# A change to a kernel

A Trainium2 kernel in raw Bass. Each change is traced through the code before it is run; then its result is given, and at the end why.

## The inputs

The reference program's inputs, by name, type and shape:

~~~text
x: float32 [4, 256, 256]
ctx_1024: float32 [4, 256, 128]
fside_BxSx2_0: float32 [4, 256, 2]
g_xattn: float32 [2]
g_ffn: float32 [2]
L0_xattn_in_proj_w: float32 [256, 128]
L0_xattn_conv_w: float32 [256, 1, 4]
L0_xattn_conv_b: float32 [256]
L0_xattn_x_proj_w: float32 [40, 256]
L0_xattn_dt_proj_w: float32 [256, 8]
L0_xattn_dt_proj_b: float32 [256]
L0_xattn_A_log: float32 [256, 16]
L0_xattn_D: float32 [256]
L0_ffn_gate_w: float32 [8, 256]
L0_ffn_gate_proj: float32 [8, 176, 256]
L0_ffn_up_proj: float32 [8, 176, 256]
L0_ffn_down_proj: float32 [8, 256, 176]
L1_xattn_Wq: float32 [256, 256]
L1_xattn_Wkv: float32 [128, 512]
L1_xattn_Wout: float32 [256, 256]
L1_xattn_bout: float32 [256]
L1_ffn_W_gate: float32 [16, 256]
L1_ffn_W_qkv: float32 [768, 256]
~~~

## The kernel

This version passes the check below. Parts that the changes do not touch are left out, as marked.

~~~python
from contextlib import ExitStack
import concourse.bass as bass
from concourse import mybir
F32 = mybir.dt.float32
BF16 = mybir.dt.bfloat16
I32 = mybir.dt.int32
ALU = mybir.AluOpType
ACT = mybir.ActivationFunctionType
AX = mybir.AxisListType
P = 128
B, L, C = 4, 256, 256
T = B * L // P
NT = B * L
# ... lines 14 to 18 left out
H1, D1 = 32, 8
H2, D2 = 16, 16
# ... lines 21 to 27 left out
RING = 4
BCR = 3
UNITS = 2 * B
# ... lines 31 to 34 left out
LAG = 2
# ... lines 36 to 39 left out
def flamingo_program(nc, d, out):
    ctx = ExitStack()
    with ctx:
        def sb(name, shape, dt=F32):
            return ctx.enter_context(nc.sbuf_tensor(name, shape, dt))
        sems = {}
        def S(name):
            if name not in sems:
                sems[name] = ctx.enter_context(nc.semaphore(name))
            return sems[name]
        x = sb("x", [P, T, C])
        xn = sb("xn", [P, T, C])
        xnT = sb("xnT", [P, 2, NT])
# ... lines 53 to 67 left out
        ident = sb("ident", [P, P])
# ... lines 69 to 86 left out
        va2 = sb("va2", [P, T, 32])
# ... lines 88 to 94 left out
        def at(o, shape, dt=F32, rows=P, row0=0):
# ... lines 96 to 110 left out
        WEIGHTS = DBU + 2048
# ... lines 112 to 139 left out
        parts = sb("parts", [P, 3, 2, NT], BF16)
# ... lines 141 to 149 left out
        PAIR = 2 * 16 * 256 // 2
        slot_at = [BCAT, PAIR, WEIGHTS, 0]
        assert BCAT + PAIR <= WEIGHTS
        Pb = [at(WEIGHTS + PAIR + 1024 * n, [4 * 256]) for n in range(4)]
# ... lines 154 to 169 left out
        mx = sb("mx", [P, 2, 2, 16])
# ... lines 171 to 174 left out
        mrow = sb("mrow", [48, 2, 256], BF16)
        rec = sb("rec", [P, T, 16])
        kt = [xn[:, 4 * h:4 * h + 4, :].rearrange("p t c -> p (t c)")[:, 0:4 * 147]
              .rearrange("p (t r) -> p t r", t=4) for h in range(2)]
        kb = sb("kb", [P, T, D2], BF16)
        qr, osb, attn = k1T, k2T, xn
# ... lines 181 to 190 left out
        psum = ctx.enter_context(nc.psum_tensor("psum", [P, 8, 512], F32))
        def bank(i, n=1):
            return psum[:, i:i + n, :].rearrange("p a b -> p (a b)")
# ... lines 194 to 198 left out
        def batch_of(u):
# ... lines 200 to 209 stand in the diff
            return 6 + (NF * q + NF - 1) % 2
# ... lines 211 to 219 left out
        def _(sp):
# ... lines 221 to 305 left out
            def load_k(u):
                k, b = 16 * half_of(u), batch_of(u)
                sp.dma_start(ks[u % RING][0:ROWS1, :, :],
                             kd.rearrange("h c a e t -> (c a e) h t")[:, k:k + 16, L * b:L * b + L])\
                  .then_inc(S(f"k_slot{u % RING}"), 16)
            def load_q(u):
                k, b = 16 * half_of(u), batch_of(u)
                for c in range(3):
                    sp.dma_start(qs[u % RING][24 * c:24 * c + 24, :, :],
                                 qd.rearrange("h a e t -> (a e) h t")[:, k:k + 16, L * b:L * b + L])\
                      .then_inc(S(f"q_slot{u % RING}"), 16)
# ... lines 317 to 319 left out
            def store_q(half, k):
                for c in range(3):
                    sp.wait_ge(S(f"q_parts{k}"), 3 * half + c + 1)
                    sp.dma_start(qd[16 * k:16 * k + 16, c, :, 512 * half:512 * half + 512],
# ... lines 324 to 330 stand in the diff
            sp.wait_ge(S("prod_ready"), SCANS)
# ... lines 332 to 351 left out
            load_q(3)
# ... lines 353 to 360 stand in the diff
                        store_q(1, 0)
                    load_q(u + LAG)
                    if u == LAG:
# ... lines 364 to 366 left out
            def store_q2(half):
                for k in range(2):
                    for c, name in enumerate(("q2_high", "q2_mid", "q2_low")):
                        sp.wait_ge(S(name), 2 * half + k + 1)
                        sp.dma_start(q2d[8 * k:8 * k + 8, c, :, 512 * half:512 * half + 512],
                                     parts[:, c, k, 512 * half:512 * half + 512]).then_inc(S("q2_stored"), 16)
                sp.wait_ge(S("q2_stored"), 96 * (half + 1))
            def load_q2(b):
                rows_of = q2d.rearrange("h a e t -> (a e) h t")[:, :, L * b:L * b + L]
                for r, n in ((0, 48), (48, 48), (96, 32)):
# ... lines 377 to 397 stand in the diff
            sp.wait_ge(S("stored"), 16 * (T // 2))
        @block.tensor
        def _(pe):
# ... lines 401 to 496 left out
            def turn_half(half, k, at, ready="xn2", turned="n2_turned"):
                for t in range(4 * half, 4 * half + 4):
                    if k == 0 and ready:
                        pe.wait_ge(S(ready), t + 1)
                    m = pe.transpose(psum[:, at, P * (t % 4):P * (t % 4) + P], xn[:, t, P * k:P * k + P], ident[:, :])
                m.then_inc(S(turned), 1)
# ... lines 503 to 525 left out
            def down(q, t):
                if t == 0:
                    pe.wait_ge(S("gu_done"), NF * (q + 1))
                for f in range(NF):
# ... lines 530 to 538 left out
                    m = pe.matmul(psum[:, down_bank(q), C * t:C * t + C],
                                  hid[:, f, L * (q % 2) + P * t:L * (q % 2) + P * t + P], downT[:, f, :],
# ... lines 541 to 567 stand in the diff
                                  xnT[:, kk, 512 * half:512 * half + 512], start=(kk == 0), stop=(kk == 1))
# ... lines 569 to 579 stand in the diff
# ... lines 580 to 618 left out
# ... lines 619 to 676 stand in the diff
                    for k in range(2):
                        pe.matmul(dst, xnT[:, k, P * t:P * t + P], wout[:, k, :], start=(k == 0), stop=False)
                    m = pe.matmul(dst, onesr[:, :], bout[:, :], start=False, stop=True)
                m.then_inc(S("proj1"), 1)
            def gate_logits(half, at):
                for t in range(4 * half, 4 * half + 4):
                    for k in range(2):
                        m = pe.matmul(psum[:, at, H2 * (t % 4):H2 * (t % 4) + H2], xnT[:, k, P * t:P * t + P],
                                      wg16[:, k, :], start=(k == 0), stop=(k == 1))
                m.then_inc(S("gate_logit"), 1)
            def q2_half(half, k, at):
                for kk in range(2):
                    m = pe.matmul(bank(at), wqkv[:, kk, P * k:P * k + P], xnT[:, kk, 512 * half:512 * half + 512],
                                  start=(kk == 0), stop=(kk == 1))
                m.then_inc(S("q2_proj"), 1)
            def keys_values(t, at):
                for kk in range(2):
                    m = pe.matmul(bank(at), xnT[:, kk, P * t:P * t + P], wqkv[:, kk, C:3 * C],
                                  start=(kk == 0), stop=(kk == 1))
                m.then_inc(S("kv_proj"), 1)
            def turn_keys(half, at):
                pe.wait_ge(S("kt_ready"), half + 1)
                for t in range(4):
# ... lines 700 to 740 stand in the diff
                        pe.wait_ge(S("n2_out"), 4)
                    if job > 2:
                        pe.wait_ge(S("q_out"), 4 + job - 2)
# ... lines 744 to 747 left out
            def probs1(u, g, kt, at):
                for j in range(4):
                    m = pe.matmul(psum[:, at + j // 2, 256 * (j % 2):256 * (j % 2) + 256],
                                  ks[u % RING][0:ROWS1 + 3, 4 * g + j, P * kt:P * kt + P],
                                  qs[u % RING][0:ROWS1 + 3, 4 * g + j, :], start=True, stop=True)
                return m
# ... lines 754 to 801 stand in the diff
                for j in range(2):
                    h = 4 * g + 2 * jj + j
# ... lines 804 to 808 left out
            def probs2(b, g, kt, at):
                q0 = P * kt
                n = 256 - q0
                for jj in range(2):
# ... lines 813 to 816 left out
                    pe.matmul(o, kx2[:, L * b + q0:L * b + q0 + P], qx2[b][:, h:h + 2, q0:256],
                              start=False, stop=False, skip_group_check=True)
# ... lines 819 to 825 stand in the diff
            def done(ins, c):
                ins.then_inc(S(f"q_parts{k}"), 1)
                eng.wait_ge(S(f"q_parts{k}"), count + c + 1)
            if n == 0:
                eng.wait_ge(S("k_stored"), 288)
                eng.wait_ge(S("q_out"), 4 * half + 2 * k + 2)
# ... lines 832 to 849 left out
        def _(act):
# ... lines 851 to 855 left out
            def rstd_half(half, n=2):
                hs = slice(4 * half, 4 * half + 4)
                act.wait_ge(S(f"mv{n}"), half + 1)
                link(act.activation(lnv[:, hs], mv[:, hs, 1], ACT.Ln, bias=consts[:, 0:1]))
                act.activation(rstd[:, hs], lnv[:, hs], ACT.Exp, scale=-0.5).then_inc(S(f"rstd{n}"), 1)
            def turned_out(half, k, at):
                act.wait_ge(S("n2_turned"), 2 * half + k + 1)
                act.activation(xnT[:, k, 512 * half:512 * half + 512], bank(at), ACT.Copy).then_inc(S("n2_out"), 1)
            def q_out(half, n, k, at):
                act.wait_ge(S("q_proj"), 4 * half + 2 * k + n + 1)
                if half == n == k == 0:
# ... lines 867 to 877 stand in the diff
# ... lines 878 to 1099 left out
            for f in range(NF):
# ... lines 1101 to 1104 left out
                    second_weight(3)
# ... lines 1106 to 1147 stand in the diff
                act.activation(gt[:, hs, :], gt[:, hs, :], ACT.Exp).then_inc(S("gexp"), 1)
            def keys_out(half, at):
                act.wait_ge(S("ks_turned"), half + 1)
# ... lines 1151 to 1178 stand in the diff
            def link(ins):
# ... lines 1180 to 1260 left out
            for i in range(1, SCANS):
# ... lines 1262 to 1266 left out
                if q >= 0:
                    for f in weighed.get(p, ()):
# ... lines 1269 to 1279 stand in the diff
                    pool.tensor_copy(o[:, :, 0:16], mb[:, :, :])
                    link(pool.tensor_tensor(mr[:, :, :], mr[:, :, :], mb[:, :, :], ALU.subtract))
# ... lines 1282 to 1302 stand in the diff
                pool.tensor_copy(parts[:, 1, k, hs], qr[:, k, hs]).then_inc(S("q2_mid"), 1)
                pool.wait_ge(S("q2_mid"), 2 * half + k + 1)
                pool.tensor_tensor(parts[:, 2, k, hs], qr[:, k, hs], parts[:, 1, k, hs], ALU.subtract)\
# ... lines 1306 to 1315 stand in the diff
            def link(ins):
# ... lines 1317 to 1394 left out
                v.scalar_tensor_tensor(xs, bank(down_bank(q)), tg[:, 2:3], xs, ALU.mult, ALU.add).then_inc(S("x2"), 1)
            def residual(n, turned, banks, gate, name, t0=0):
                for c in range(n):
                    v.wait_ge(S(turned), t0 // 2 + c + 1)
                    xs = x[:, t0 + 2 * c:t0 + 2 * c + 2, :].rearrange("p a b -> p (a b)")
                    v.scalar_tensor_tensor(xs, bank(banks[c]), tg[:, gate:gate + 1], xs, ALU.mult, ALU.add)\
                     .then_inc(S(name), 1)
# ... lines 1402 to 1412 left out
            def half_stats(half, n=2, t0=0):
                for t in range(max(4 * half, t0), 4 * half + 4):
                    last = tile_stats(t, n)
                link(last)
                for t in range(4 * half, 4 * half + 4):
                    last = v.bn_aggr(mv[:, t, :], stats[:, t, :])
                last.then_inc(S(f"mv{n}"), 1)
            def half_apply(half, n=2):
                v.wait_ge(S(f"rstd{n}"), half + 1)
# ... lines 1422 to 1437 stand in the diff
                hs = slice(2 * q, 2 * q + 2)
# ... lines 1439 to 1516 left out
            for f in range(NF):
# ... lines 1518 to 1522 left out
                if f == 2:
                    for t in (4, 5):
# ... lines 1525 to 1556 stand in the diff
                v.tensor_copy(gl[:, hs, :], psum[:, at, 0:4 * H2].rearrange("p (t e) -> p t e", t=4))\
                 .then_inc(S("gl_read"), 1)
                v.wait_ge(S("gl_read"), half + 1)
# ... lines 1560 to 1562 left out
            def best_weight(half):
                hs = slice(4 * half, 4 * half + 4)
# ... lines 1565 to 1577 stand in the diff
                g4 = kvp[:, t % 2, :].rearrange("p (s h e) -> p s h e", s=2, h=H2)
                v.wait_ge(S("kv_proj"), t + 1)
                v.tensor_tensor(g4, bank(at).rearrange("p (s h e) -> p s h e", s=2, h=H2),
                                gi[:, t, :].unsqueeze(1).unsqueeze(3).to_broadcast([P, 2, H2, D2]), ALU.mult)\
                 .then_inc(S("kv_read"), 1)
                v.wait_ge(S("kv_read"), t + 1)
# ... lines 1584 to 1587 left out
            def key_stack(half):
# ... lines 1589 to 1591 left out
                for c in range(3):
# ... lines 1593 to 1597 left out
                    for a in range(3):
                        r = D2 * (3 * c + a)
                        v.tensor_copy(kt[half][:, :, r:r + D2], src)
# ... lines 1601 to 1665 stand in the diff
    import concourse.bacc as bacc
# ... lines 1667 to 1738 left out
~~~

## The check

Each version is built for the chip and then run in the instruction-level simulator with its race detector on. The run must end, and the outputs must be finite and agree with the reference within bounds. A version can fail by a data race, a semaphore race, a deadlock, NaN or inf, wrong values, a read of memory that it has not written, or a refusal by the build. The simulator fills memory that was never written with NaN and refuses most reads of bytes that still belong to an earlier tile.

## Change 1, to the kernel above

~~~diff
--- before.py
+++ after.py
@@ -200,10 +200,29 @@
             return 2 * (u // 4) + u % 2
         def half_of(u):
             return u // 2 % 2
-        def m_loaded(tag, u):
-            return 48 * (u // RING + 1 if tag == "1" else UNITS // RING + 1)
+        def m_loaded(u):
+            return 48 * (u // RING + 1)
         ctx_jobs_of = {2: (0,), 3: (1,), 4: (2, 3), 5: (4, 5), 6: (6, 7), 7: (8, 9)}
         unit_after = {1: 2, 2: 3, 4: 4, 5: 5, 7: 6, 8: 7}
+        maxima_at = {(v, i): range(16 * v + 2 * i, 16 * v + 2 * i + 2) for v in range(LAG, UNITS) for i in range(8)}
+        for v, s, i0, counts in ((8, 9, 1, (2, 3, 3, 3, 3, 2)), (9, 10, 0, (2,) * 8), (10, 12, 2, (4,) * 4),
+                                 (11, 13, 0, (6, 4, 4, 2))):
+            for c in range(len(counts)):
+                n = 16 * v + sum(counts[:c])
+                maxima_at[s, i0 + c] = range(n, n + counts[c])
+        prob_of = {s: s - LAG for s in range(LAG, UNITS + LAG)}
+        prob_of.update({11: 8, 12: 9, 13: 10, 14: 11})
+        turn_at = {(v + 1, 1): v for v in range(1, UNITS)}
+        turn_at.update({(10, 1): 8, (11, 1): 9, (12, 7): 10, (13, 6): 11})
+        STEPS = range(LAG, 16)
+        def value_at(s, i):
+            if i == 0:
+                return 4 * prob_of[s - 1] + 3 if s - 1 in prob_of else None
+            return 4 * prob_of[s] + i // 2 - 1 if i % 2 == 0 and s in prob_of else None
+        def half_at(s):
+            return 0 if s < 8 else 1
+        def side_place(s, i):
+            return (0, 8 * (s - 8) + i) if s < 11 else (1, 8 * (s - 11) + i - 1)
         def y_bank(q):
             return 4 + q % 2
         def down_bank(q):
@@ -324,7 +343,7 @@
                                  parts[:, c, k, 512 * half:512 * half + 512]).then_inc(S("q_stored"), 16)
                 sp.wait_ge(S("q_stored"), 48 * (2 * half + k + 1))
             def load_m(u):
-                sp.wait_ge(S("m_copied1"), u + 1)
+                sp.wait_ge(S("m_copied"), u + 1)
                 for c in range(3):
                     sp.dma_start(qs[u % RING][ROWS1 + c:ROWS1 + 1 + c, :, :], mrow[16 * c:16 * c + 16, u % 2, :])\
                       .then_inc(S(f"m_slot{u % RING}"), 16)
@@ -353,8 +372,8 @@
             load_m(1)
             for u in range(LAG, UNITS):
                 if u + LAG < UNITS:
-                    sp.wait_ge(S("lt1"), 8 * (u - LAG + 1))
-                    sp.wait_ge(S("logit1"), 16 * (u - LAG + 1))
+                    sp.wait_ge(S("lt"), 8 * (u - LAG + 1))
+                    sp.wait_ge(S("logit"), 16 * (u - LAG + 1))
                     load_k(u + LAG)
                     if u == LAG:
                         load_m(u)
@@ -377,21 +396,17 @@
                     sp.dma_start(qs2[b][r:r + n, :, :], rows_of[0:n]).then_inc(S(f"q_slot{b}"), 16)
                 sp.dma_start(qx2[b][0:16, :, :], rows_of[32:48]).then_inc(S(f"q_slot{b}"), 16)
             def load_m2(b):
-                sp.wait_ge(S("m_copied2"), b + 1)
+                sp.wait_ge(S("m_copied"), UNITS + b + 1)
                 for c in range(3):
                     sp.dma_start(qx2[b][16 + c:17 + c, :, :], mrow[16 * c:16 * c + 16, b % 2, :])\
                       .then_inc(S(f"m_slot{b}"), 16)
-            store_q2(0)
-            for b in range(2):
-                sp.wait_ge(S("lt1"), 8 * (b + RING + 1))
-                load_q2(b)
-            load_m2(0)
-            store_q2(1)
-            for b in range(2, B):
-                sp.wait_ge(S("lt1"), 8 * (b + RING + 1))
-                load_q2(b)
-            for b in range(1, B):
-                load_m2(b)
+            for half in range(2):
+                store_q2(half)
+                for b in (2 * half, 2 * half + 1):
+                    sp.wait_ge(S("lt"), 8 * (b + RING + 1))
+                    load_q2(b)
+                for b in (2 * half, 2 * half + 1):
+                    load_m2(b)
             for t in range(T // 2):
                 sp.wait_ge(S("fin_ready"), t + 1)
                 sp.dma_start(ot[:, 2 * t:2 * t + 2, :], x[:, 2 * t:2 * t + 2, :]).then_inc(S("stored"), 16)
@@ -541,27 +556,29 @@
                                   start=(f == 0), stop=(f == NF - 1))
                 if t:
                     m.then_inc(S("down"), 1)
-            def some_maxima(tag, maxima, s, i, jj, at=0):
-                n = 16 * s + 2 * i + jj
+            def maxima(n):
+                u, i, jj = n // 16, n % 16 // 2, n % 2
+                if n % 16 == 0:
+                    (ready1(u) if u < UNITS else ready2(u - UNITS))
                 if n >= 2:
-                    pe.wait_ge(S("max" + tag), n - 1)
-                maxima(s, i, jj, at).then_inc(S("logit" + tag), 1)
+                    pe.wait_ge(S("max"), n - 1)
+                (maxima1(u, i, jj) if u < UNITS else maxima2(u - UNITS, i, jj)).then_inc(S("logit"), 1)
             def ready1(u):
                 pe.wait_ge(S(f"k_slot{u % RING}"), 16 + 16 * (u // RING + 1))
                 pe.wait_ge(S(f"q_slot{u % RING}"), 48 * (u // RING + 1))
-            def maxima1(u, i, jj, at):
+            def maxima1(u, i, jj):
                 qt, g = i // 4, i % 4
                 for j in range(2):
                     h = 4 * g + 2 * jj + j
-                    m = pe.matmul(psum[:, at + jj, 256 * j:256 * j + 256],
+                    m = pe.matmul(psum[:, jj, 256 * j:256 * j + 256],
                                   qs[u % RING][0:ROWS1, h, P * qt:P * qt + P],
                                   ks[u % RING][0:ROWS1, h, :], start=True, stop=True)
                 return m
-            def turn_m(u, at, tag="1"):
-                pe.wait_ge(S("m_parts" + tag), u + 1)
+            def turn_m(u, at):
+                pe.wait_ge(S("m_parts"), u + 1)
                 for qt in range(2):
                     m = pe.transpose(psum[0:48, at, P * qt:P * qt + P], m3[:, u % 2, qt, :], ident[:, :])
-                m.then_inc(S("m_turned" + tag), 1)
+                m.then_inc(S("m_turned"), 1)
             def q_half(half, n, k, at):
                 for kk in range(2):
                     m = pe.matmul(bank(at), (wq1, wq2)[n][:, kk, P * k:P * k + P],
@@ -569,11 +586,8 @@
                 m.then_inc(S("q_proj"), 1)
             def early_maxima(n):
                 if n == 0:
-                    ready1(0)
                     pe.wait_ge(S("q_out"), 4)
-                if n == 16:
-                    ready1(1)
-                some_maxima("1", maxima1, n // 16, n % 16 // 2, n % 2)
+                maxima(n)
             pe.wait_ge(S("ld_moe"), 64)
             pe.wait_ge(S("ld_down"), 16)
             for q in range(3):
@@ -619,58 +633,43 @@
             for t in range(2):
                 down(3, t)
             pe.wait_ge(S("ld_heads"), 32)
-            def attention(tag, units, first, slots_ready, maxima, probs, values, side):
-                for s in range(first, units + LAG + 1):
-                    for i in range(8):
-                        if s < units:
-                            if i == 0:
-                                slots_ready(s)
-                            some_maxima(tag, maxima, s, i, 0)
-                        if i == 1 and 1 <= s <= units:
-                            if s > LAG + 1:
-                                pe.wait_ge(S("o_norm" + tag), 2 * (s - LAG - 1))
-                            if tag == "1" and s == LAG + 1:
-                                pe.wait_ge(S("q_out"), 8)
-                            if tag == "1" and s == LAG:
-                                pe.wait_ge(S("x2"), 4)
-                            turn_m(s - 1, 7, tag)
-                        u = s - LAG
-                        if 0 <= u < units:
-                            n = 8 * u + i
-                            if i == 0:
-                                pe.wait_ge(S(f"m_slot{u % RING}"), m_loaded(tag, u))
-                            if n >= 2:
-                                pe.wait_ge(S("prob" + tag), n - 1)
-                            probs(u, i // 2, i % 2, 2 + 2 * (i % 2)).then_inc(S("lt" + tag), 1)
-                        if s < units:
-                            some_maxima(tag, maxima, s, i, 1)
-                        if i % 2 == 0:
-                            G = 4 * u + i // 2 - 1
-                            if 0 <= G < 4 * units:
-                                pe.wait_ge(S("prob" + tag), 2 * G + 2)
-                                if G:
-                                    pe.wait_ge(S("o_copied" + tag), G)
-                                for kt in range(2):
-                                    q0 = P * kt if tag == "2" else 0
-                                    for j in range(4):
-                                        m = pe.matmul(psum[32 * j:32 * j + 32, 6, q0:256], values(G, kt, j),
-                                                      Pb[2 * (G % 2) + kt][:, (256 - q0) * j:(256 - q0) * (j + 1)],
-                                                      start=(kt == 0), stop=(kt == 1), skip_group_check=True,
-                                                      tile_position=(0, 32 * j))
-                                m.then_inc(S("o_sum" + tag), 1)
-                        if i in (2, 4) and 0 <= u - 1 < units:
-                            qt = i // 2 - 1
-                            pe.wait_ge(S("o_copied" + tag), 4 * u)
-                            pe.wait_ge(S("m_copied" + tag), min(s, units))
-                            if qt or u >= 2:
-                                pe.wait_ge(S("o_norm" + tag), 2 * (u - 1) + qt)
-                            for g in range(4):
-                                m = pe.transpose(psum[:, 7, P * g:P * g + P],
-                                                 osb[:, (u - 1) % 2, 256 * g + P * qt:256 * g + P * qt + P],
-                                                 ident[:, :])
-                            m.then_inc(S("o_turned" + tag), 1)
-                        if side:
-                            side(s, i)
+            def weighed_values(G):
+                u = G // 4
+                pe.wait_ge(S("prob"), 2 * G + 2)
+                if G:
+                    pe.wait_ge(S("o_copied"), G)
+                for kt in range(2):
+                    q0 = P * kt if u >= UNITS else 0
+                    for j in range(4):
+                        v = values1(G, kt, j) if u < UNITS else va2[:, 2 * (u - UNITS) + kt, :]
+                        m = pe.matmul(psum[32 * j:32 * j + 32, 6, q0:256], v,
+                                      Pb[2 * (G % 2) + kt][:, (256 - q0) * j:(256 - q0) * (j + 1)],
+                                      start=(kt == 0), stop=(kt == 1), skip_group_check=True,
+                                      tile_position=(0, 32 * j))
+                m.then_inc(S("o_sum"), 1)
+            def turn_values(s, u, qt):
+                pe.wait_ge(S("o_copied"), 4 * u + 4)
+                pe.wait_ge(S("m_copied"), {9: 8, 10: 9, 12: 10, 13: 11, 14: 12, 15: 12}.get(s, s))
+                if u or qt:
+                    pe.wait_ge(S("o_norm"), 2 * u + qt)
+                for g in range(4):
+                    m = pe.transpose(psum[:, 7, P * g:P * g + P], osb[:, u % 2, 256 * g + P * qt:256 * g + P * qt + P],
+                                     ident[:, :])
+                m.then_inc(S("o_turned"), 1)
+            def turn_maxima(s, u):
+                if s == LAG:
+                    pe.wait_ge(S("x2"), 4)
+                elif s == LAG + 1:
+                    pe.wait_ge(S("q_out"), 8)
+                else:
+                    pe.wait_ge(S("o_norm"), {10: 14, 11: 16, 12: 18, 13: 20}.get(s, 2 * (s - LAG - 1)))
+                if s == 7:
+                    pe.wait_ge(S("a_out0"), 2)
+                if s == 8:
+                    pe.wait_ge(S("x3"), 2)
+                if s == 11:
+                    pe.wait_ge(S("a_out1"), 2)
+                turn_m(u, 7)
             def project(half, c, at):
                 for t in range(4 * half + 2 * c, 4 * half + 2 * c + 2):
                     dst = psum[:, at, C * (t % 2):C * (t % 2) + C]
@@ -700,41 +699,53 @@
                     pe.transpose(psum[:, at, P * t:P * t + P], kt[half][:, t, 0:P], ident[:, :])
                     m = pe.transpose(psum[0:19, at + 1, P * t:P * t + P], kt[half][:, t, P:P + 19], ident[:, :])
                 m.then_inc(S("ks_turned"), 1)
-            def side1(s, i):
-                j = 8 * (s - UNITS) + i
-                if j in (-3, -2):
-                    if j == -3:
-                        pe.wait_ge(S("o_norm1"), 2 * (UNITS - 3))
-                    else:
-                        pe.wait_ge(S("a_out0"), 1)
-                    turn_half(0, j + 3, 7, None, "a_turned")
-                if j == 0:
-                    pe.wait_ge(S("max1"), 16 * UNITS)
+            def side(s, i):
+                half, p = side_place(s, i)
+                if (s, i) in ((6, 6), (10, 6)):
+                    pe.wait_ge(S("o_norm"), 8 * (half_at(s) + 1))
+                    turn_half(half_at(s), 0, 7, None, "a_turned")
+                if (s, i) in ((6, 7), (10, 7)):
+                    pe.wait_ge(S(f"a_out{half_at(s)}"), 1)
+                    turn_half(half_at(s), 1, 7, None, "a_turned")
+                if (s, i) == (7, 6):
+                    pe.wait_ge(S("o_norm"), 10)
                     pe.wait_ge(S("a_out0"), 2)
+                    project(0, 0, 7)
+                if (s, i) == (7, 7):
+                    pe.wait_ge(S("x3"), 1)
+                    project(0, 1, 7)
+                if (s, i) == (11, 0):
+                    pe.wait_ge(S("max"), 16 * 10)
+                    pe.wait_ge(S("a_out1"), 2)
                     for c in range(2):
-                        project(0, c, c)
-                if j == 6:
-                    pe.wait_ge(S("x3"), 2)
+                        project(1, c, c)
+                if p == 2:
+                    pe.wait_ge(S("max"), 16 * (UNITS + 2 * half))
+                    pe.wait_ge(S("x3"), 2 * half + 2)
                     for k in range(2):
-                        turn_half(0, k, k, "xn3", "n3_turned")
-                if j == 7:
-                    pe.wait_ge(S("n3_out0"), 2)
-                    gate_logits(0, 1)
-                    q2_half(0, 0, 0)
-                if j == 8:
-                    pe.wait_ge(S("gl_read"), 1)
-                    q2_half(0, 1, 1)
-                if 9 <= j < 13:
-                    t = j - 9
-                    if t < 2:
-                        pe.wait_ge(S("q2_read"), t + 1)
-                    else:
-                        pe.wait_ge(S("kv_read"), t - 1)
-                    keys_values(t, t % 2)
+                        turn_half(half, k, k, "xn3", "n3_turned")
+                if p == 3:
+                    pe.wait_ge(S(f"n3_out{half}"), 2)
+                    gate_logits(half, 1)
+                    q2_half(half, 0, 0)
+                if p == 4:
+                    pe.wait_ge(S("gl_read"), half + 1)
+                    q2_half(half, 1, 1)
+                if p == 5:
+                    for n in range(2):
+                        pe.wait_ge(S("q2_read"), 2 * half + n + 1)
+                        keys_values(4 * half + n, n)
+                if p == 6:
+                    for n in range(2):
+                        pe.wait_ge(S("kv_read"), 4 * half + n + 1)
+                        keys_values(4 * half + n + 2, n)
+                if p == 8:
+                    pe.wait_ge(S("kv_read"), 4 * half + 4)
+                    turn_keys(half, 0)
                 job = 8 * (s - LAG) + i - 3
                 if 0 <= job < 6:
                     if job == 0:
-                        pe.wait_ge(S("m_copied1"), 2)
+                        pe.wait_ge(S("m_copied"), 2)
                     if job == 1:
                         pe.wait_ge(S("n2_out"), 3)
                     if job == 2:
@@ -754,48 +765,10 @@
             def values1(G, kt, j):
                 h = (2 * batch_of(G // 4) + kt) * H1 + 16 * half_of(G // 4) + 4 * (G % 4) + j
                 return vflat[:, V1 * h:V1 * h + 32]
-            attention("1", UNITS, LAG, ready1, maxima1, probs1,
-                      values1,
-                      side1)
-            pe.wait_ge(S("kv_read"), 4)
-            turn_keys(0, 0)
-            pe.wait_ge(S("o_norm1"), 2 * UNITS)
-            pe.wait_ge(S("prob1"), 8 * UNITS)
-            for k in range(2):
-                turn_half(1, k, 2 + k, None, "a_turned")
-            def side2(s, i):
-                j = 8 * s + i
-                if j == 1:
-                    pe.wait_ge(S("a_out1"), 2)
-                    for c in range(2):
-                        project(1, c, 2 + c)
-                if j == 6:
-                    for k in range(2):
-                        turn_half(1, k, 4 + k, "xn3", "n3_turned")
-                if j == 7:
-                    pe.wait_ge(S("n3_out1"), 2)
-                    pe.wait_ge(S("x3"), 4)
-                    gate_logits(1, 2)
-                    q2_half(1, 0, 3)
-                if j == 8:
-                    q2_half(1, 1, 4)
-                if 9 <= j < 13:
-                    t = j - 5
-                    if t == 5:
-                        pe.wait_ge(S("gl_read"), 2)
-                    if t > 5:
-                        pe.wait_ge(S("kv_read"), t - 1)
-                    keys_values(t, 5 - 3 * (t % 2))
-                if j == 14:
-                    pe.wait_ge(S("q2_read"), 4)
-                    turn_keys(1, 3)
-                if j == 15:
-                    pe.wait_ge(S("ks_out"), 4)
-                    pe.wait_ge(S("kv_read"), T)
             def ready2(b):
                 pe.wait_ge(S("ks_out"), 2 * (b // 2) + 2)
                 pe.wait_ge(S(f"q_slot{b}"), 48 * (UNITS // RING) + 64)
-            def maxima2(b, i, jj, at):
+            def maxima2(b, i, jj):
                 qt, g = i // 4, i % 4
                 n = P * (qt + 1)
                 o = psum[:, jj, 0:2 * n]
@@ -819,7 +792,32 @@
                     m = pe.matmul(o.rearrange("p (j k) -> p j k", j=2)[:, :, 0:P], identb[:, :], maskB[:, :, 0:P],
                                   start=False, stop=True, skip_group_check=True)
                 return m
-            attention("2", B, 0, ready2, maxima2, probs2, lambda G, kt, j: va2[:, 2 * (G // 4) + kt, :], side2)
+            for s in STEPS:
+                now = prob_of.get(s)
+                for i in range(8):
+                    turns = maxima_at.get((s, i), ())
+                    for n in turns[:(len(turns) + 1) // 2]:
+                        maxima(n)
+                    if (s, i) in turn_at:
+                        turn_maxima(s, turn_at[s, i])
+                    if now is not None:
+                        n = 8 * now + i
+                        if i == 0:
+                            pe.wait_ge(S(f"m_slot{now % RING}"), m_loaded(now))
+                        if n >= 2:
+                            pe.wait_ge(S("prob"), n - 1)
+                        if now < UNITS:
+                            m = probs1(now, i // 2, i % 2, 2 + 2 * (i % 2))
+                        else:
+                            m = probs2(now - UNITS, i // 2, i % 2, 2 + 2 * (i % 2))
+                        m.then_inc(S("lt"), 1)
+                    for n in turns[(len(turns) + 1) // 2:]:
+                        maxima(n)
+                    if value_at(s, i) is not None:
+                        weighed_values(value_at(s, i))
+                    if i in (2, 4) and s - 1 in prob_of:
+                        turn_values(s, prob_of[s - 1], i // 2 - 1)
+                    side(s, i)
         def rotate_step(eng, step, half, k, n):
             hs = slice(512 * half, 512 * half + 512)
             q, p2, count = qr[:, k, hs], tmpq_of[half][:, k, :], 3 * half
@@ -867,11 +865,11 @@
                     act.wait_ge(S("k_parts"), 6)
                 dst = tmpq_of[half][:, k, :] if n else qr[:, k, 512 * half:512 * half + 512]
                 act.activation(dst, bank(at), ACT.Copy).then_inc(S("q_out"), 1)
-            def m_out(u, tag, at):
-                act.wait_ge(S("m_turned" + tag), u + 1)
+            def m_out(u, at):
+                act.wait_ge(S("m_turned"), u + 1)
                 if u >= 2:
-                    act.wait_ge(S(f"m_slot{(u - 2) % RING}"), m_loaded(tag, u - 2))
-                act.activation(mrow[:, u % 2, :], psum[0:48, at, 0:256], ACT.Copy).then_inc(S("m_copied" + tag), 1)
+                    act.wait_ge(S(f"m_slot{(u - 2) % RING}"), m_loaded(u - 2))
+                act.activation(mrow[:, u % 2, :], psum[0:48, at, 0:256], ACT.Copy).then_inc(S("m_copied"), 1)
             def load(dst, name, s):
                 act.dma_start(dst, d[name]).then_inc(S(s), 16)
             load(convw, "convw", "ld_conv")
@@ -1106,42 +1104,8 @@
                 if f < 2:
                     q_out(0, f, 1, 2 + f)
             act.preload_act_table_set(LN_EXP)
-            m_out(0, "1", 5)
+            m_out(0, 5)
             rstd_half(1)
-            def attention(tag, units, first, scale, side):
-                for s in range(first, units + LAG + 1):
-                    u = s - LAG
-                    for i in range(8):
-                        if i == 1 and 1 <= s <= units:
-                            m_out(s - 1, tag, 7)
-                        if 0 <= u < units:
-                            n, g, kt = 8 * u + i, 4 * u + i // 2, i % 2
-                            act.wait_ge(S("lt" + tag), n + 1)
-                            if g >= 2:
-                                act.wait_ge(S("o_sum" + tag), g - 1)
-                            w2n = 512 - 256 * kt if tag == "2" else 512
-                            act.activation(Pb[2 * (g % 2) + kt][:, 0:2 * w2n].rearrange("p (a b) -> p a b", a=2),
-                                           psum[:, 2 + 2 * kt:4 + 2 * kt, 0:w2n], ACT.Exp, scale=scale)\
-                               .then_inc(S("prob" + tag), 1)
-                        G = 4 * u + i // 2 - 1
-                        if i % 2 == 0 and 0 <= G < 4 * units:
-                            act.wait_ge(S("o_sum" + tag), G + 1)
-                            if G >= 8 and G % 4 == 0:
-                                act.wait_ge(S("o_turned" + tag), 2 * (G // 4 - 1))
-                            act.activation(osb[:, G // 4 % 2, 256 * (G % 4):256 * (G % 4) + 256], psum[:, 6, 0:256],
-                                           ACT.Copy).then_inc(S("o_copied" + tag), 1)
-                        side(s, i)
-            def side1(s, i):
-                job = 8 * (s - LAG) + i - 3
-                if 0 <= job < 2:
-                    turned_out(1, job, 7)
-                if 2 <= job < 6:
-                    q_out(1, job % 2, (job - 2) // 2, 7)
-                j = 8 * (s - UNITS) + i
-                if j == 4:
-                    rstd_half(0, 3)
-                if j == 8:
-                    gate_exp(0)
             def gate_exp(half):
                 act.wait_ge(S("gdiff"), half + 1)
                 hs = slice(4 * half, 4 * half + 4)
@@ -1151,28 +1115,57 @@
                 hs = slice(512 * half, 512 * half + 512)
                 act.activation(ks2[:, hs], bank(at), ACT.Copy).then_inc(S("ks_out"), 1)
                 act.activation(kx2[:, hs], psum[0:19, at + 1, :], ACT.Copy).then_inc(S("ks_out"), 1)
-            def half_out(turned, at, done):
-                for k in range(2):
-                    act.wait_ge(S(turned), k + 3)
-                    act.activation(xnT[:, k, 512:1024], bank(at + k), ACT.Copy).then_inc(S(done), 1)
-            def side2(s, i):
-                j = 8 * s + i
-                if j == 4:
-                    rstd_half(1, 3)
-                if j == 6:
-                    half_out("n3_turned", 4, "n3_out1")
-                if j in (7, 8):
-                    k = j - 7
-                    act.wait_ge(S("q2_proj"), k + 3)
-                    act.activation(parts[:, 0, k, 512:1024], bank(3 + k), ACT.Copy).then_inc(S("q2_high"), 1)
-                if j == 8:
-                    gate_exp(1)
-                if j == 14:
-                    keys_out(1, 3)
-            attention("1", UNITS, LAG, float(D1) ** -0.5, side1)
-            keys_out(0, 0)
-            half_out("a_turned", 2, "a_out1")
-            attention("2", B, 0, float(D2) ** -0.5, side2)
+            def half_out(half, k, at, turned, done):
+                act.wait_ge(S(turned), 2 * half + k + 1)
+                act.activation(xnT[:, k, 512 * half:512 * half + 512], bank(at), ACT.Copy).then_inc(S(done), 1)
+            def q2_high(half, k, at):
+                if k == 0:
+                    act.wait_ge(S("q_stored"), 96 * (half + 1))
+                act.wait_ge(S("q2_proj"), 2 * half + k + 1)
+                act.activation(parts[:, 0, k, 512 * half:512 * half + 512], bank(at), ACT.Copy)\
+                   .then_inc(S("q2_high"), 1)
+            def side(s, i):
+                half, p = side_place(s, i)
+                if (s, i) in ((6, 6), (6, 7), (10, 6), (10, 7)):
+                    half_out(half_at(s), i - 6, 7, "a_turned", f"a_out{half_at(s)}")
+                if p == 0:
+                    rstd_half(half, 3)
+                if p == 2:
+                    for k in range(2):
+                        half_out(half, k, k, "n3_turned", f"n3_out{half}")
+                if p in (3, 4):
+                    q2_high(half, p - 3, p - 3)
+                if p == 4:
+                    gate_exp(half)
+                if p == 8:
+                    keys_out(half, 0)
+                job = 8 * (s - LAG) + i - 3
+                if 0 <= job < 2:
+                    turned_out(1, job, 7)
+                if 2 <= job < 6:
+                    q_out(1, job % 2, (job - 2) // 2, 7)
+            for s in STEPS:
+                now = prob_of.get(s)
+                for i in range(8):
+                    if (s, i) in turn_at:
+                        m_out(turn_at[s, i], 7)
+                    if now is not None:
+                        n, g, kt = 8 * now + i, 4 * now + i // 2, i % 2
+                        act.wait_ge(S("lt"), n + 1)
+                        if g >= 2:
+                            act.wait_ge(S("o_sum"), g - 1)
+                        wide = 512 - 256 * kt if now >= UNITS else 512
+                        act.activation(Pb[2 * (g % 2) + kt][:, 0:2 * wide].rearrange("p (a b) -> p a b", a=2),
+                                       psum[:, 2 + 2 * kt:4 + 2 * kt, 0:wide], ACT.Exp,
+                                       scale=float(D1 if now < UNITS else D2) ** -0.5).then_inc(S("prob"), 1)
+                    G = value_at(s, i)
+                    if G is not None:
+                        act.wait_ge(S("o_sum"), G + 1)
+                        if G >= 8 and G % 4 == 0:
+                            act.wait_ge(S("o_turned"), 2 * (G // 4 - 1))
+                        act.activation(osb[:, G // 4 % 2, 256 * (G % 4):256 * (G % 4) + 256], psum[:, 6, 0:256],
+                                       ACT.Copy).then_inc(S("o_copied"), 1)
+                    side(s, i)
         @block.gpsimd
         def _(pool):
             chain = [0]
@@ -1269,11 +1262,11 @@
                         weigh(NF * q + f)
             for f in weighed[8]:
                 weigh(2 * NF + f)
-            def maxima_parts(tag, first, last):
+            def maxima_parts(first, last):
                 for u in range(first, last):
-                    pool.wait_ge(S("max" + tag), 16 * (u + 1))
+                    pool.wait_ge(S("max"), 16 * (u + 1))
                     if u >= 2:
-                        pool.wait_ge(S("m_turned" + tag), u - 1)
+                        pool.wait_ge(S("m_turned"), u - 1)
                     o = m3[:, u % 2, :, :]
                     link(pool.tensor_scalar(mr[:, :, :], mx[:, u % 2, :, :], -1.0, 0.0, ALU.mult, ALU.add))
                     link(pool.tensor_copy(mb[:, :, :], mr[:, :, :]))
@@ -1282,21 +1275,21 @@
                     link(pool.tensor_copy(mb[:, :, :], mr[:, :, :]))
                     pool.tensor_copy(o[:, :, 16:32], mb[:, :, :])
                     pool.tensor_tensor(o[:, :, 32:48], mr[:, :, :], mb[:, :, :], ALU.subtract)\
-                        .then_inc(S("m_parts" + tag), 1)
-                    pool.wait_ge(S("m_parts" + tag), u + 1)
+                        .then_inc(S("m_parts"), 1)
+                    pool.wait_ge(S("m_parts"), u + 1)
             rotate(pool, link, 0, 1)
             for f in range(NF):
                 weigh(3 * NF + f)
             pool.wait_ge(S("q_parts1"), 3)
-            maxima_parts("1", 0, 2)
+            maxima_parts(0, 2)
             pool.wait_ge(S("rstd2"), 2)
             for t in range(4, 8):
                 pool.tensor_scalar(xn[:, t, :], x[:, t, :], mv[:, t, 0:1], rstd[:, t:t + 1],
                                    ALU.subtract, ALU.mult).then_inc(S("xn2"), 1)
             pool.wait_ge(S("xn2"), T)
-            maxima_parts("1", 2, 3)
+            maxima_parts(2, 3)
             rotate(pool, link, 1, 1)
-            maxima_parts("1", 3, UNITS)
+            maxima_parts(3, UNITS)
             def q2_parts(half, k):
                 hs = slice(512 * half, 512 * half + 512)
                 pool.wait_ge(S("q2_read"), 2 * half + k + 1)
@@ -1306,10 +1299,10 @@
                     .then_inc(S("q2_low"), 1)
             for k in range(2):
                 q2_parts(0, k)
-            maxima_parts("2", 0, 1)
+            maxima_parts(UNITS, UNITS + 2)
             for k in range(2):
                 q2_parts(1, k)
-            maxima_parts("2", 1, B)
+            maxima_parts(UNITS + 2, UNITS + B)
         @block.vector
         def _(v):
             chain = [0]
@@ -1422,16 +1415,16 @@
                 for t in range(4 * half, 4 * half + 4):
                     v.tensor_scalar(xn[:, t, :], x[:, t, :], mv[:, t, 0:1], rstd[:, t:t + 1],
                                     ALU.subtract, ALU.mult).then_inc(S(f"xn{n}"), 1)
-            def some_maxima(tag, s, i, jj, at=0):
+            def maxima(n):
+                u, i, jj = n // 16, n % 16 // 2, n % 2
                 qt, g = i // 4, i % 4
-                n = P * (qt + 1) if tag == "2" else 256
-                v.wait_ge(S("logit" + tag), 16 * s + 2 * i + jj + 1)
-                if s >= 2 and i == jj == 0:
-                    v.wait_ge(S("m_parts" + tag), s - 1)
+                w = P * (qt + 1) if u >= UNITS else 256
+                v.wait_ge(S("logit"), n + 1)
+                if u >= 2 and n % 16 == 0:
+                    v.wait_ge(S("m_parts"), u - 1)
                 h = 4 * g + 2 * jj
-                v.tensor_reduce(mx[:, s % 2, qt, h:h + 2],
-                                psum[:, at + jj, 0:2 * n].rearrange("p (j k) -> p j k", j=2),
-                                AX.X, ALU.max).then_inc(S("max" + tag), 1)
+                v.tensor_reduce(mx[:, u % 2, qt, h:h + 2], psum[:, jj, 0:2 * w].rearrange("p (j k) -> p j k", j=2),
+                                AX.X, ALU.max).then_inc(S("max"), 1)
             def choice(q, n):
                 return psum[:, y_bank(q), 2 * E * n:2 * E * n + 2 * E].rearrange("p (t e) -> p t e", t=2)
             def best_two(q, n):
@@ -1525,32 +1518,19 @@
                         tile_stats(t, 2)
                 if f >= MAX0:
                     for n in range(2 * (f - MAX0), 2 * (f - MAX0) + 2):
-                        some_maxima("1", n // 16, n % 16 // 2, n % 2)
+                        maxima(n)
             for n in range(16, 32):
-                some_maxima("1", n // 16, n % 16 // 2, n % 2)
+                maxima(n)
             second_residual(3)
             half_stats(1, 2, 6)
-            def attention(tag, units, first, finish, side):
-                for s in range(first, units + LAG + 1):
-                    u = s - LAG
-                    for i in range(8):
-                        if s < units:
-                            for jj in range(2):
-                                some_maxima(tag, s, i, jj)
-                        if i in (3, 5) and 0 <= u - 1 < units:
-                            finish(u - 1, (i - 3) // 2)
-                        side(s, i)
             def finish1(u, qt):
                 t, k = 2 * batch_of(u) + qt, half_of(u)
-                v.wait_ge(S("o_turned1"), 2 * u + qt + 1)
+                v.wait_ge(S("o_turned"), 2 * u + qt + 1)
                 o = bank(7).rearrange("p (h e) -> p h e", e=32)
                 link(v.reciprocal(rec[:, t, :], o[:, :, D1]))
                 v.tensor_tensor(attn[:, t, P * k:P * k + P].rearrange("p (h e) -> p h e", e=D1), o[:, :, 0:D1],
                                 rec[:, t, :].unsqueeze(2).to_broadcast([P, 16, D1]), ALU.mult)\
-                 .then_inc(S("o_norm1"), 1)
-            def half_out(half, k, at, turned, done):
-                v.wait_ge(S(turned), 2 * half + k + 1)
-                v.tensor_copy(xnT[:, k, 512 * half:512 * half + 512], bank(at)).then_inc(S(done), 1)
+                 .then_inc(S("o_norm"), 1)
             def best_head(half, at):
                 hs = slice(4 * half, 4 * half + 4)
                 v.wait_ge(S("gate_logit"), half + 1)
@@ -1565,13 +1545,8 @@
                 v.wait_ge(S("gexp"), half + 1)
                 link(v.tensor_reduce(gs[:, hs], gt[:, hs, :], AX.X, ALU.add))
                 link(v.reciprocal(gm[:, hs], gs[:, hs]))
-            def q2_high(half, k, at):
+            def q2_rest(half, k, at):
                 hs = slice(512 * half, 512 * half + 512)
-                v.wait_ge(S("q2_proj"), 2 * half + k + 1)
-                if half == k == 0:
-                    v.wait_ge(S("q_stored"), 192)
-                if half == 0:
-                    v.tensor_copy(parts[:, 0, k, hs], bank(at)).then_inc(S("q2_high"), 1)
                 v.wait_ge(S("q2_high"), 2 * half + k + 1)
                 v.tensor_tensor(qr[:, k, hs], bank(at), parts[:, 0, k, hs], ALU.subtract).then_inc(S("q2_read"), 1)
             def keys_values(t, at):
@@ -1601,65 +1576,50 @@
                     if c < 2:
                         link(v.tensor_tensor(key, key, kb[:, hs, :], ALU.subtract))
                 v.memset(kt[half][:, :, 144:147], 1.0).then_inc(S("kt_ready"), 1)
-            def side1(s, i):
-                if s == LAG and i == 7:
+            def side(s, i):
+                if (s, i) == (LAG, 7):
                     rotate(v, link, 1, 0)
-                j = 8 * (s - UNITS) + i
-                if j in (-3, -2):
-                    half_out(0, j + 3, 7, "a_turned", "a_out0")
-                if j == 1:
-                    residual(2, "proj1", (0, 1), 1, "x3", 0)
-                    half_stats(0, 3)
-                if j == 5:
-                    half_apply(0, 3)
-                if j == 6:
-                    for k in range(2):
-                        half_out(0, k, k, "n3_turned", "n3_out0")
-                if j == 7:
-                    best_head(0, 1)
-                    q2_high(0, 0, 0)
-                if j == 8:
-                    q2_high(0, 1, 1)
-                if j == 9:
-                    best_weight(0)
-                if 9 <= j < 13:
-                    keys_values(j - 9, (j - 9) % 2)
-                if j == 13:
-                    key_stack(0)
-            def side2(s, i):
-                j = 8 * s + i
-                if j == 2:
-                    residual(2, "proj1", (2, 3), 1, "x3", 4)
-                    half_stats(1, 3)
-                if j == 5:
-                    half_apply(1, 3)
-                if j == 7:
-                    best_head(1, 2)
-                    q2_high(1, 0, 3)
-                if j == 8:
-                    q2_high(1, 1, 4)
-                if j == 9:
-                    best_weight(1)
-                if 9 <= j < 13:
-                    t = j - 5
-                    keys_values(t, 5 - 3 * (t % 2))
-                if j == 13:
-                    key_stack(1)
-            attention("1", UNITS, LAG, finish1, side1)
+                half, p = side_place(s, i)
+                if (s, i) in ((7, 6), (7, 7)):
+                    residual(1, "proj1", (7,), 1, "x3", 2 * (i - 6))
+                if (s, i) == (11, 0):
+                    residual(2, "proj1", (0, 1), 1, "x3", 4)
+                if p == 0:
+                    half_stats(half, 3)
+                if p == 1:
+                    half_apply(half, 3)
+                if p == 3:
+                    best_head(half, 1)
+                if p in (3, 4):
+                    q2_rest(half, p - 3, p - 3)
+                if p == 5:
+                    best_weight(half)
+                if p in (5, 6):
+                    for n in range(2):
+                        keys_values(4 * half + 2 * (p - 5) + n, n)
+                if p == 7:
+                    key_stack(half)
             def finish2(b, qt):
                 t = 2 * b + qt
-                v.wait_ge(S("o_turned2"), t + 1)
+                v.wait_ge(S("o_turned"), 2 * UNITS + t + 1)
                 o = bank(7).rearrange("p (h e) -> p h e", e=32)
                 link(v.reciprocal(rec[:, t, :], o[:, :, D2]))
                 f = fin[:, t % 2, :]
                 v.tensor_tensor(f.rearrange("p (h e) -> p h e", e=D2), o[:, :, 0:D2],
                                 rec[:, t, :].unsqueeze(2).to_broadcast([P, H2, D2]), ALU.mult)\
-                 .then_inc(S("o_norm2"), 1)
-                v.wait_ge(S("o_norm2"), t + 1)
+                 .then_inc(S("o_norm"), 1)
+                v.wait_ge(S("o_norm"), 2 * UNITS + t + 1)
                 m = v.scalar_tensor_tensor(x[:, t, :], f, tg[:, 3:4], x[:, t, :], ALU.mult, ALU.add)
                 if t % 2:
                     m.then_inc(S("fin_ready"), 1)
-            attention("2", B, 0, finish2, side2)
+            for s in STEPS:
+                for i in range(8):
+                    for n in maxima_at.get((s, i), ()):
+                        maxima(n)
+                    if i in (3, 5) and s - 1 in prob_of:
+                        now, qt = prob_of[s - 1], (i - 3) // 2
+                        (finish1(now, qt) if now < UNITS else finish2(now - UNITS, qt))
+                    side(s, i)
 def kernel(**inputs):
     import ml_dtypes
     import numpy as np
~~~

### Trace

1. Hunks in diff order.
   - Helpers: `maxima_at`, `prob_of`, `turn_at`, `value_at`, `side_place`. One schedule covers units 0-7 (first attention) and 8-11 (second).
   - SP: merged names `m_copied`, `lt`, `logit`; `store_q2`/`load_q2`/`load_m2` regrouped by half.
   - PE: `maxima(n)` on banks 0/1; a single loop; `side` on banks 0, 1 and 7.
   - ACT: one loop; `half_out` and `q2_high` are all on ACT now.
   - Pool: `maxima_parts` over units 0-11, `q2_parts` between them.
   - DVE: `maxima(n)`, one loop, `q2_rest`, residuals on bank 7 or 0/1.

2. Schedule by hand. Units 2-7 have maxima at steps 2-7. Unit 8 is at (9,1..6) with 2+3+3+3+3+2=16, unit 9 at step 10 with 8x2, unit 10 at (12,2..5) with 4x4, unit 11 at (13,0..3) with 6+4+4+2=16. Probabilities: steps 2-9 give 0-7, step 10 none, 11-14 give 8-11. `value_at(10,0)` is 31, `value_at(11,0)` is None, `value_at(12,0)` is 35, `value_at(15,0)` is 47. All 48 groups occur once and in order, as `o_sum`, `o_copied` count them.

3. Are the merged counters consistent? `finish2` waits `o_turned >= 2*UNITS+t+1`; its first value is 17, after 16 from units 0-7. `load_m2(0)` waits `m_copied >= 9`. `m_loaded(8)=48*3=144`: slot 0 receives 48 for each of units 0 and 4 and then 48 from `load_m2(0)`. `q_slot0` reaches 96+64=160, which `ready2` asks. Each merged engine semaphore still has one incrementing engine. The Trainium skill's page on DMA says only a full 16 per transfer proves landing; these waits are for full totals. Closed.

4. Bank 7, early. (6,6): `o_norm >= 8`. Units 0-3 finish by (6,5), giving exactly 8 and filling attn tiles 0-3. ACT copies to `a_out0`; (6,7) waits `a_out0 >= 1`; (7,1) waits `a_out0 >= 2`. (7,6) waits `o_norm >= 10`, which unit 4 reaches at (7,5); `project(0,0,7)`. (7,7) waits `x3 >= 1`, and (8,1) `x3 >= 2`. `residual(1,...,2*(i-6))` waits `proj1` 1, then 2. Ordered.

5. Bank 7, late. (10,1): `o_norm >= 14` covers unit 6, finished at step 9; turn of unit 8. (10,2) `m_copied >= 9`. (10,6) `o_norm >= 16`. (11,1) adds `a_out1 >= 2`. (12,2) `m_copied >= 10`; (12,7) `o_norm >= 18` covers unit 8 finished at (12,5); (13,2) `m_copied >= 11`; (13,6) `o_norm >= 20`; (14,2) and (15,2) `m_copied >= 12`. Each writer waits for the previous reader.

6. Banks 0/1 between maxima and side work. For half 0, p=2 is (8,2): `max >= 128`, every reader of units 0-7. n3 transposes go to banks 0, 1; `n3_out0 >= 2` gates `gate_logits` (bank 1) and `q2_half` (bank 0). `gl_read` gates the second `q2_half` on bank 1. `q2_read` gates `keys_values`; DVE's `q2_rest` waits `q2_high`, so ACT's read precedes it. `kv_read >= 4` gates `turn_keys`. Could maxima 128 overwrite keys before ACT reads? `maxima` calls `ready2(0)` first, `ks_out >= 2`, both ACT reads. For half 1, (11,0) waits `max >= 160`, and (12,2) `ready2(2)` waits `ks_out >= 4`. Closed both times. By the Trainium skill's PSUM page an access by two engines to the same bank and quadrant at the same time is an error; none remains unordered.

7. Does anything wait in a circle? Half 0: DVE stats (8,0), ACT `rstd_half` (8,0), DVE apply (8,1), PE turns (8,2), ACT copies (8,2), PE logits (8,3), DVE `best_head` (8,3), ACT `gate_exp` (8,4). At (8,3) DVE's `finish1(5,0)` needs the transpose PE issued at (8,2) before its side. Forward only.
   - (9,1) `ready2(0)` needs `load_q2(0)`, hence `store_q2(0)`, hence Pool `q2_parts(0,k)`, which follows `maxima_parts(3,8)`: `max >= 128` and `m_turned >= 6`, both met by step 7.
   - Its `lt >= 40` and, for b=1, 48 are met by units 0-5.
   - (11,0) prob 8 needs `load_m2(0)`, whose `m_copied` 9 comes at (10,1). SP then needs `m_copied` 10, at (11,1), before `store_q2(1)`.
   - (12,2) `ready2(2)` needs `q2_parts(1,k)`; `q2_read` 3,4 come at (11,4),(11,5), Pool being past unit 9. `lt` 56 and 64 are done.
   - Pool then reads unit 10 at `max >= 176`, DVE (12,5); PE turns it at (12,7). Unit 11: `max` 192 at (13,3), turn at (13,6). No cycle.

8. Mid-attention buffers. At (11,0), `prob >= 63` protects bank 2 and `o_sum >= 31` protects `Pb[0]`. `mx` for unit 10 waits `m_parts >= 9`; m3 for unit 10 waits `m_turned >= 9`. `m_out(10)` waits slot 0 at 144 before rewriting `mrow[:,0]`, which `load_m2(0)` read.

9. `q2_high` drops 192 for `q_stored >= 96*(half+1)`. Does 96 free half 0 of `parts`? `store_q` waits `48*(2*half+k+1)` after each call, so 96 means both half-0 stores have ended. Half 1 waits 192. `qr` half 0 is read only to make the parts stored by then, as far as the printed lines show.

10. xn/attn/kt alias. `half_apply(0)` overwrites tiles 0-3 after `a_turned`, project and `proj1`. `key_stack(0)` follows n3 transposes through `gate_logit`. Unit 6 and 7 finishes write tiles 4-7 only. xnT half 0 is rewritten by ACT after `n3_turned`, behind `project` on PE, where matmuls complete in order (Trainium skill, TensorE page).

11. Operand legality: ACT copies PSUM into SBUF, allowed; Pool touches no PSUM. No allocation grows. New overlap: `keys_out(0,0)` writes `ks2`/`kx2` at (9,0), while units 6 and 7 may still read their slots; formerly it followed the last first-attention exp. The placement of `ks2` and `kx2` is among left-out lines, so this stays unresolved and is not a finding.

12. Weighing: every printed wait has its producer earlier in the common order, and every bank handover is gated. The riskiest new access is unit 8's maxima writing banks 0/1 after half 0's keys; `pe.wait_ge(S("ks_out"), 2 * (b // 2) + 2)` closes it. The residual doubt is the unseen address of `ks2`/`kx2`. The forecast is that the check passes.

Verdict before the run: it passes the check (chance of passing: 77 in 100).

### Result

The version passed the check. It also gave the right result on a Trainium2 chip.

## Why change 1 passed

A near version deadlocked:

~~~text
DeadlockException: Deadlock detected!
simulate(): machine quiescent with 14 timeline(s) still parked — deadlock:
  Core 0: PE is stuck at I-1319 (EventSemaphore, just before kernel.py:516): m_copied1 (Sem185) is 0 and must be >= 2. Nothing found on this core adds to it.
  Core 0: ACT is stuck at I-3824 (Activation, kernel.py:865): n2_turned (Sem176) is 2 and must be >= 3. PE I-1326 (Matmult, kernel.py:516) would add 1, but comes 4 instructions after I-1319, where PE is stuck; 1 more instruction would add to it.
  Core 0: PL is stuck at I-4631 (EventSemaphore, just before kernel.py:12
~~~

From that version to this one:

~~~diff
--- before.py
+++ after.py
@@ -747,8 +747,4 @@
                     if job == 0:
                         pe.wait_ge(S("m_copied"), 2)
-                job = 8 * (s - LAG) + i - 3
-                if 0 <= job < 6:
-                    if job == 0:
-                        pe.wait_ge(S("m_copied1"), 2)
                     if job == 1:
                         pe.wait_ge(S("n2_out"), 3)
~~~

The rename folds `m_copied1` and `m_copied2` into one counter, `m_copied`. `S(name)` creates a semaphore the first time a name is used, so a leftover old name still builds and simply names a counter that nothing increments. The place that could break most easily is the job 0 wait in PE's `side`, reached at s=2, i=3. This version has `pe.wait_ge(S("m_copied"), 2)`. ACT supplies both counts through `m_out(0, 5)` and, at (2,1), `m_out(1, 7)`, each ending in `.then_inc(S("m_copied"), 1)`. The second is issued before ACT's own job 0 at (2,3), so the wait is met.

The near version kept that line but also had a second job block with `pe.wait_ge(S("m_copied1"), 2)`. Its message matches: PE is stuck at I-1319 with `m_copied1` 0, must be >= 2, and "Nothing found on this core adds to it". ACT's `turned_out(1, 0, 7)` needs `n2_turned` >= 3 and has 2; PE I-1326 would add 1 but comes after the stuck wait. Deleting the duplicated lines removes the block. The deciding rule, that a wait needs an increment under the same name, comes from the code and the message.

The trace in hindsight. The forecast was right. Steps 3 and 7 carry it: merged counters and forward order; their numbers recount correctly. But neither tested the renamed job 0 wait at (2,3), where the near version hung.

Step 11 is false in "units 6 and 7 may still read their slots": before `keys_out(0, 0)`, ACT's exp at (9,0) waits `lt` >= 57, so the 56 groups of units 0 to 6 are complete; only unit 7 remains. Its `ks2`/`kx2` doubt rests on left-out placement; the passing runs met no fault there.

Step 12 overstates "every printed wait has its producer earlier": increments for `ld_moe` and `k_stored` are not printed. Step 3's "one incrementing engine" does not extend to `xn2`, which Pool and ACT both increment, ACT in left-out lines. Step 9 on `qr` also rests on left-out lines.

To carry over. When semaphores are merged or renamed and the helper creates them on first use, match each wait's name with a printed increment, including waits inside side jobs and duplicated blocks.
